# A change to a kernel

A Trainium2 kernel in Tile for eight cores. Each change is traced through the code before it is run; then its result is given, and at the end why.

## The inputs

From the reference program:

~~~python
kernel_name = 'mk_flamingo_gated_d1_seqx_r8_8a1ce5'
~~~

The reference program's inputs, by name, type and shape, before any split over the cores:

~~~text
x: bfloat16 [128, 64, 128]
ctx_1024: bfloat16 [128, 64, 128]
g_xattn: bfloat16 [1]
g_ffn: bfloat16 [1]
L0_xattn_Wq: bfloat16 [128, 128]
L0_xattn_Wk: bfloat16 [128, 128]
L0_xattn_Wv: bfloat16 [128, 128]
L0_xattn_Wp: bfloat16 [128, 128]
L0_xattn_bp: bfloat16 [128]
L0_ffn_gate_kernel: bfloat16 [128, 8]
L0_ffn_w0_kernel: bfloat16 [8, 128, 256]
L0_ffn_w1_kernel: bfloat16 [8, 128, 256]
L0_ffn_wo_kernel: bfloat16 [8, 256, 128]
~~~

## The kernel

This version passes the check below.

~~~python
import numpy as np
import ml_dtypes
from concourse import mybir
F32 = mybir.dt.float32
BF16 = mybir.dt.bfloat16
AF = mybir.ActivationFunctionType
OP = mybir.AluOpType
AX = mybir.AxisListType
NE = 8
def input_shard_spec():
    eight = ("core_a", "core_b", "hbm")
    return {"x": (eight, None, None), "ctx_1024": (eight, None, None)}
def _consts():
    pos = np.arange(64, dtype=np.float64)
    theta = 1.0 / 10000.0 ** (2.0 * np.arange(64) / 128.0)
    ang = pos[:, None] * theta[None, :]
    c = np.repeat(np.cos(ang), 2, axis=1)
    s = np.repeat(np.sin(ang), 2, axis=1)
    s[:, 0::2] *= -1.0
    feat = np.stack([c.T, s.T], axis=1).reshape(128, 128)
    tok = np.tile(np.stack([c, s], axis=1).reshape(64, 256), (2, 1))
    mask = np.zeros((128, 4, 64))
    for p in range(128):
        mask[p, (p % 32) // 8, :] = 1.0
    mask = np.ascontiguousarray(mask.reshape(128, 256).astype(ml_dtypes.bfloat16)).view(np.float32)
    f32 = np.concatenate([mask, feat, tok], axis=1).astype(np.float32)
    sel = np.zeros((128, 8, 128))
    for n in range(8):
        sel[n, n, :] = 1.0
    eye = np.eye(128)
    cen = (eye - 1.0 / 128.0).astype(ml_dtypes.bfloat16)
    return eye.astype(ml_dtypes.bfloat16), cen, sel.reshape(128, 1024).astype(ml_dtypes.bfloat16), f32
BIAS = (18500, 14700, 3000, 900)
ABIAS = (5900, 1500, 5100, 5800)
PBIAS = (27000, -900, 2700, 24600)
VBIAS = (10400, 2500, 3600, 2800)
WARM = 1.6
FILL = 0.0
RATE = 1.05
OWED = 100
CREDIT = 600
FILL_TO = 8000
KP = (0, 1, 2)
VP = (0, 1, 2, 3)
PB = {(0, 3), (0, 4), (0, 6), (0, 7), (1, 1), (1, 2), (1, 3), (2, 1), (2, 4), (2, 5), (2, 6), (3, 3)}
ENGINES = ("PE", "ACT", "DVE", "POOL", "SP")
LIMIT = {"s": 3, "a": 2, "b": 2, "o": 1, "gl": 4, "prod": 4, "xs": 3, "h1s": 3}
SAB = ("s", "a", "b")
class _Plan:
    def __init__(self):
        self.ops, self.writer, self.readers, self.kind, self.release = [], {}, {}, {}, {}
        self.bias, self.now_bias, self.warm, self.cols = [], 0, WARM, []
    def val(self, name, *kinds):
        self.kind[name] = kinds
    def at(self, name, t):
        self.release[name] = t
    def op(self, engines, fn, r=(), w=(), lat=0, heavy=0, cols=None):
        self.bias.append(self.now_bias)
        k = len(self.ops)
        engines = dict(engines)
        self.cols.append(cols if cols is not None else 1.2 * engines.get("PE", 0))
        if self.warm and "PE" in engines:
            engines["PE"] = int(engines["PE"] / self.warm)
        self.ops.append((engines, fn, tuple(r), tuple(w), lat, heavy))
        for n in r:
            self.readers.setdefault(n, []).append(k)
        for n in w:
            self.writer.setdefault(n, []).append(k)
    @staticmethod
    def gap(a, b):
        if a == b:
            return 0 if a == "PE" else 60
        return 205 if a == "PE" else 155
    def run(self, noise=None):
        n = len(self.ops)
        preds = [set() for _ in range(n)]
        for k, (_, _, r, w, _, _) in enumerate(self.ops):
            for name in r:
                preds[k].update(p for p in self.writer.get(name, ()) if p != k)
        succ = [[] for _ in range(n)]
        for k in range(n):
            for p in preds[k]:
                succ[p].append(k)
        cost = [max(o[5], min(o[0].values())) for o in self.ops]
        rank = [None] * n
        order, seen = [], [len(p) for p in preds]
        stack = [k for k in range(n) if not seen[k]]
        while stack:
            k = stack.pop()
            order.append(k)
            for j in succ[k]:
                seen[j] -= 1
                if not seen[j]:
                    stack.append(j)
        assert len(order) == n, [self.ops[k][2:4] for k in range(n) if seen[k]]
        for k in reversed(order):
            rank[k] = cost[k] + self.ops[k][4] + max([rank[j] + 150 for j in succ[k]], default=0)
        rank = [x + b for x, b in zip(rank, self.bias)]
        free = {e: 0 for e in ENGINES}
        used = {k: 0 for k in LIMIT}
        end, eng, done = [None] * n, [None] * n, []
        left = {name: len(v) for name, v in self.readers.items()}
        live, frees = set(), []
        wait = [len(p) for p in preds]
        ready = []
        def arrive(k):
            t = max([self.release.get(x, 0) for x in self.ops[k][2]], default=0)
            ready.append((k, t))
        for k in range(n):
            if not wait[k]:
                arrive(k)
        now, starts = 0, []
        while len(done) < n:
            for f in [f for f in frees if f[0] <= now]:
                used[f[1]] -= 1
                frees.remove(f)
            nxt, pick = None, None
            for k, rel in ready:
                engines, _, r, w, _, _ = self.ops[k]
                new, need, blocked = [], {}, False
                for x in w:
                    if x in self.kind and x not in live:
                        c = next((c for c in self.kind[x] if used[c] + need.get(c, 0) < LIMIT[c]), None)
                        blocked |= c is None
                        need[c] = need.get(c, 0) + 1
                        new.append((x, c))
                best = None
                for e, c in engines.items():
                    t = rel
                    for p in preds[k]:
                        t = max(t, end[p] + self.ops[p][4] + self.gap(eng[p], e))
                    fin = max(t, free[e], now) + c
                    if best is None or fin < best[0]:
                        best = (fin, e, c, max(t, free[e]))
                _, e, c, t = best
                if t <= now and not blocked:
                    key = (rank[k], -c)
                    if pick is None or key > pick[0]:
                        pick = (key, k, e, c, new)
                elif t > now and (nxt is None or t < nxt):
                    nxt = t
            if pick is None:
                later = [f[0] for f in frees]
                cand = [t for t in later + [nxt] if t is not None]
                assert cand, ("stuck", now, used, [x for x in live if left[x]], [self.ops[k][2:4] for k, _ in ready])
                now = min(cand)
                continue
            _, k, e, cost_, new = pick
            ready = [x for x in ready if x[0] != k]
            for x, c in new:
                live.add(x)
                used[c] += 1
                self.kind[x] = (c,)
            end[k], eng[k], free[e] = now + cost_, e, now + cost_
            starts.append((now, k, e))
            done.append(k)
            for x in self.ops[k][2]:
                left[x] -= 1
                if not left[x] and x in self.kind:
                    frees.append((end[k] + 150, self.kind[x][0]))
            for j in succ[k]:
                wait[j] -= 1
                if not wait[j]:
                    arrive(j)
        self.makespan = max(end)
        return starts
    def emit(self, starts, filler, until):
        last, owed = 0, 0.0
        for t, k, e in starts:
            if e == "PE" and t < until:
                owed += RATE * (t - last)
                n = max(0, int((t - last) / 66 + FILL) if t > 6000 else int((t - last - 60) / 130))
                n = max(n, int((owed - OWED) / 128)) if t > 6000 else n
                filler(n)
                owed -= 128 * n
            self.ops[k][1](e)
            if e == "PE":
                c = self.ops[k][0][e]
                owed = max(owed + RATE * c - self.cols[k], -CREDIT)
                last = t + c
def kernel(tc, ins, outs):
    nc = tc.nc
    out = outs[0]
    eye_np, cen_np, sel_np, f32_np = _consts()
    c_eye = nc.inline_tensor(eye_np, name="c_eye")
    c_cen = nc.inline_tensor(cen_np, name="c_cen")
    c_sel = nc.inline_tensor(sel_np, name="c_sel")
    c_f32 = nc.inline_tensor(f32_np, name="c_f32")
    NF = f32_np.shape[1]
    xv = ins["x"][:, :, :].flatten_outer_dims().rearrange("(h g p i) e -> h p g (i e)", h=2, g=2, i=2)
    cv = ins["ctx_1024"][:, :, :].flatten_outer_dims().rearrange("(h g p i) e -> h p g (i e)", h=2, g=2, i=2)
    with (
        tc.sbuf_pool(name="const", bufs=1) as cp,
        tc.sbuf_pool(name="act", bufs=1) as ap_,
        tc.sbuf_pool(name="work", bufs=4) as wk,
        tc.psum_pool(name="ps_s", bufs=3) as pss,
        tc.psum_pool(name="ps_a", bufs=2) as psa,
        tc.psum_pool(name="ps_b", bufs=2) as psb,
        tc.psum_pool(name="ps_o", bufs=1) as pso,
    ):
        x_in = [cp.tile([128, 4, 128], BF16, name=f"x_in{h}") for h in range(2)]
        ctx_in = [cp.tile([128, 4, 128], BF16, name=f"ctx_in{h}") for h in range(2)]
        ident = cp.tile([128, 128], BF16, name="ident")
        cen = cp.tile([128, 128], BF16, name="cen")
        sel8 = cp.tile([128, 8, 128], BF16, name="sel8")
        cf = cp.tile([128, NF], F32, name="cf")
        wload = [cp.tile([128, 128], BF16, name=f"wload{i}") for i in range(4)]
        gsc = cp.tile([128, 2], BF16, name="gsc")
        bpl = cp.tile([1, 128], BF16, name="bpl")
        gate = cp.tile([128, 8], BF16, name="gate")
        w0 = cp.tile([128, 8, 256], BF16, name="w0")
        w1 = cp.tile([128, 8, 256], BF16, name="w1")
        wo = cp.tile([128, 8, 2, 128], BF16, name="wo")
        gi = lambda t: t[:].rearrange("p (g i) e -> p g (i e)", i=2)
        nc.sync.dma_start(out=gi(x_in[0]), in_=xv[0])
        nc.scalar.dma_start(out=gi(ctx_in[0]), in_=cv[0])
        nc.sync.dma_start(out=ident[:], in_=c_eye[:, :])
        nc.scalar.dma_start(out=wload[1][:], in_=ins["L0_xattn_Wk"][:, :])
        nc.sync.dma_start(out=wload[0][:], in_=ins["L0_xattn_Wq"][:, :])
        nc.scalar.dma_start(out=cf[:, 0:256], in_=c_f32[:, 0:256])
        nc.sync.dma_start(out=wload[2][:], in_=ins["L0_xattn_Wv"][:, :])
        nc.scalar.preload_act_table_set("exp_and_others")
        nc.sync.dma_start(out=cf[:, 256:512], in_=c_f32[:, 256:512])
        nc.sync.dma_start(out=gi(ctx_in[1]), in_=cv[1])
        nc.sync.dma_start(out=gi(x_in[1]), in_=xv[1])
        nc.sync.dma_start(out=gsc[:, 0:1], in_=ins["g_xattn"][:].unsqueeze(0).to_broadcast([128, 1]))
        nc.sync.dma_start(out=gsc[:, 1:2], in_=ins["g_ffn"][:].unsqueeze(0).to_broadcast([128, 1]))
        nc.sync.dma_start(out=wload[3][:], in_=ins["L0_xattn_Wp"][:, :])
        nc.sync.dma_start(out=gate[:], in_=ins["L0_ffn_gate_kernel"][:, :])
        nc.sync.dma_start(out=cen[:], in_=c_cen[:, :])
        nc.sync.dma_start(out=bpl[:], in_=ins["L0_xattn_bp"][:].unsqueeze(0))
        nc.sync.dma_start(out=sel8[:].rearrange("p n m -> p (n m)"), in_=c_sel[:, :])
        nc.sync.dma_start(out=w0[:], in_=ins["L0_ffn_w0_kernel"][:, :, :].rearrange("n e h -> e n h"))
        nc.sync.dma_start(out=w1[:], in_=ins["L0_ffn_w1_kernel"][:, :, :].rearrange("n e h -> e n h"))
        nc.sync.dma_start(
            out=wo[:].rearrange("p n c e -> p n (c e)"),
            in_=ins["L0_ffn_wo_kernel"][:, :, :].rearrange("n (p c) e -> p n (c e)", c=2))
        msk = cf[:, 0:128].bitcast(BF16).rearrange("p (m q) -> p m q", m=4)
        ctab = cf[:, 128:256].rearrange("p (s q) -> p s q", s=2)
        vtab = cf[:, 256:512]
        ones1 = cp.tile([2, 128], BF16, name="ones1")
        mhalf = cp.tile([128, 4], F32, name="mhalf")
        vflat = [ap_.tile([128, 576], BF16, name=f"vblk{h}") for h in range(4)]
        vblk = [v[:].rearrange("p (a b c d) -> p a b c d", a=2, b=16, c=2) for v in vflat]
        th = cp.tile([128, 2], F32, name="th")
        thh = cp.tile([128, 1], F32, name="thh")
        Q4 = range(4)
        qt = lambda nm, shp, dt: [ap_.tile(shp, dt, name=f"{nm}{q}") for q in Q4]
        xT = qt("xT", [128, 256], BF16)
        xn = qt("xn", [128, 2, 128], BF16)
        xnT = qt("xnT", [128, 2, 128], BF16)
        qT = qt("qT", [128, 256], BF16)
        ctxT = qt("ctxT", [128, 256], BF16)
        kk = qt("kk", [128, 2, 256], BF16)
        vv = qt("vv", [128, 2, 2, 128], BF16)
        vvs = qt("vvs", [128, 2, 2, 128], BF16)
        kks = qt("kks", [128, 2, 256], BF16)
        qexp = qt("qexp", [128, 4, 4, 64], BF16)
        kT = qt("kT", [128, 256], BF16)
        pts = [[ap_.tile([128, 2, 2, 4, 64], BF16, name=f"pt{q}_{g}") for g in range(2)] for q in Q4]
        rec = qt("rec", [128, 16, 2], F32)
        attn = qt("attn", [128, 2, 128], BF16)
        aT = qt("aT", [128, 256], BF16)
        x1 = qt("x1", [128, 2, 128], F32)
        x2 = qt("x2", [128, 2, 128], BF16)
        x2T = qt("x2T", [128, 256], BF16)
        wTr = qt("wTr", [128, 256], BF16)
        wB = qt("wB", [128, 8, 256], BF16)
        res = qt("res", [128, 2, 128], BF16)
        every = qt("every", [128, 8, 256], BF16)
        st1, st2 = qt("st1", [128, 2, 6], F32), qt("st2", [128, 2, 6], F32)
        mv1, mv2 = qt("mv1", [128, 2, 2], F32), qt("mv2", [128, 2, 2], F32)
        ve1, ve2 = qt("ve1", [128, 2], F32), qt("ve2", [128, 2], F32)
        rs1, rs2 = qt("rs1", [128, 2], F32), qt("rs2", [128, 2], F32)
        top, ss = qt("top", [128, 2, 8], F32), qt("ss", [128, 2, 1], F32)
        uu, sel, tt = qt("uu", [128, 2, 8], F32), qt("sel", [128, 2, 8], F32), qt("tt", [128, 2, 8], F32)
        ww = qt("ww", [128, 2, 128], BF16)
        wd = [nc.dram_tensor(f"wd{q}", [8, 256], BF16) for q in Q4]
        wall = [cp.tile([128, 128], BF16, name=f"wall{i}") for i in range(3)]
        wallv = cp.tile([128, 256], BF16, name="wallv")
        gcc = cp.tile([128, 2, 8], BF16, name="gcc")
        gc_f = cp.tile([128, 8], F32, name="gc_f")
        wpg_f = cp.tile([128, 8], F32, name="wpg_f")
        wpr = cp.tile([128, 136], BF16, name="wpr")
        wpg_lo = cp.tile([128, 8], BF16, name="wpg_lo")
        idg = cp.tile([128, 136], BF16, name="idg")
        bpr = cp.tile([2, 136], BF16, name="bpr")
        bps = cp.tile([1, 128], BF16, name="bps")
        bpc = cp.tile([128, 2], BF16, name="bpc")
        bg = cp.tile([2, 8], F32, name="bg")
        plan = _Plan()
        EN_ = {"DVE": nc.vector, "POOL": nc.gpsimd}
        op, val, at = plan.op, plan.val, plan.at
        T = {}
        pools = {"s": pss, "a": psa, "b": psb, "o": pso}
        def bank(name, shape, dt):
            if name not in T:
                (k,) = plan.kind[name]
                T[name] = pools[k].tile(shape, dt, name=k)
            return T[name]
        def work(name, shape, dt):
            if name not in T:
                T[name] = wk.tile(shape, dt, name=plan.kind[name][0])
            return T[name]
        def copy(e, out, in_):
            if e == "ACT":
                return nc.scalar.copy(out, in_)
            return nc.vector.tensor_copy(out=out, in_=in_)
        def vset(q):
            nc.vector.memset(vflat[q][:].bitcast(F32), 0.0)
            for b in range(2):
                nc.vector.memset(vblk[q][64 * b : 64 * b + 64, :, :, b, 8:9], 1.0)
        sw = lambda a: a.rearrange("p (m t) -> p m t", t=2)
        xt = lambda src, q: [src[q // 2][:, 2 * (q % 2) + i, :] for i in range(2)]
        def transp(name, srcs):
            p = bank(name, [128, 2, 128], BF16)
            for i, s in enumerate(srcs):
                nc.tensor.transpose(p[0 : s.free_size(), i, :], s, ident[:])
        def wtr(i):
            nc.tensor.transpose(bank(f"ptw{i}", [128, 2, 128], BF16)[:, 0, :], wload[i][:], ident[:])
        for nm, t in (("inx01", 11020), ("ident", 11700), ("ctx01", 11600), ("Wk", 12050), ("Wq", 12300), ("cfa", 12800),
                      ("Wv", 13000), ("cfb", 13600), ("ctx23", 14000), ("inx23", 14400), ("g", 14800), ("Wp", 15300),
                      ("gate", 15600), ("cen", 16100), ("bpl", 16300), ("sel8", 16700), ("w0", 18600), ("w1", 20200), ("wo", 21800)):
            at(nm, t - 8700)
        xs_ = {0: "inx01", 1: "inx01", 2: "inx23", 3: "inx23"}
        cs_ = {0: "ctx01", 1: "ctx01", 2: "ctx23", 3: "ctx23"}
        for q in Q4:
            op({"DVE": 350}, lambda e, q=q: vset(q), w=[f"vset{q}"])
        def ev(name, n):
            return {"ACT": int(51 + 0.833 * n), "DVE": int(66 + 0.52 * n)}
        val("ptw0", "s", "a", "b"), val("ptw1", "s", "a", "b"), val("ptw2", "s", "a", "b"), val("ptw3", "s", "a", "b")
        op({"PE": 107}, lambda e: wtr(1), r=["Wk", "ident"], w=["ptw1"])
        def f(e):
            p = T["ptw1"][:, 0, :]
            copy(e, wall[1][:], p)
            for t in range(2):
                copy(e, sw(wall[2][:])[:, :, t], sw(p)[:, :, 1 - t])
        op({"ACT": 370, "DVE": 393}, f, r=["ptw1"], w=["wallk"])
        op({"PE": 107}, lambda e: wtr(0), r=["Wq", "ident"], w=["ptw0"])
        op(ev("", 128), lambda e: copy(e, wall[0][:], T["ptw0"][:, 0, :]), r=["ptw0"], w=["wallq"])
        op({"PE": 107}, lambda e: wtr(2), r=["Wv", "ident"], w=["ptw2"])
        def f(e):
            p = T["ptw2"][:, 0, :]
            copy(e, wallv[:, 0:128], p)
            for t in range(2):
                copy(e, sw(wallv[:, 128:256])[:, :, t], sw(p)[:, :, 1 - t])
        op({"ACT": 370, "DVE": 393}, f, r=["ptw2"], w=["wallv"])
        def f(e):
            nc.scalar.activation(th[:], gsc[:], AF.Tanh)
            nc.scalar.mul(thh[:], th[:, 1:2], 0.5)
        op({"ACT": 300}, f, r=["g"], w=["th"])
        op({"PE": 107}, lambda e: wtr(3), r=["Wp", "ident"], w=["ptw3"])
        def f(e):
            if e == "ACT":
                nc.scalar.mul(wpr[:, 0:128], T["ptw3"][:, 0, :], th[:, 0:1])
            else:
                nc.vector.tensor_scalar(out=wpr[:, 0:128], in0=T["ptw3"][:, 0, :], scalar1=th[:, 0:1], scalar2=None, op0=OP.mult)
        op({"ACT": 251, "DVE": 200}, f, r=["ptw3", "th"], w=["wpr"])
        val("pg", "s"), val("pg2", "s"), val("pb1", "s"), val("pb2", "s")
        op({"PE": 30}, lambda e: nc.tensor.matmul(bank("pg", [128, 8], F32)[:], lhsT=cen[:], rhs=gate[:], start=True, stop=True),
           r=["cen", "gate"], w=["pg"])
        def f(e):
            nc.vector.tensor_copy(out=gc_f[:], in_=T["pg"][:])
            nc.vector.tensor_copy(out=gcc[:, 0, :], in_=gc_f[:])
            nc.vector.tensor_tensor(out=gcc[:, 1, :], in0=gc_f[:], in1=gcc[:, 0, :], op=OP.subtract)
        op({"DVE": 480}, f, r=["pg"], w=["gcc"])
        def f(e):
            p = bank("pg2", [128, 8], F32)
            for r in range(2):
                nc.tensor.matmul(p[:], lhsT=wload[3][:], rhs=gcc[:, r, :], start=(r == 0), stop=(r == 1))
        op({"PE": 60}, f, r=["gcc", "Wp"], w=["pg2"])
        def f(e):
            nc.vector.tensor_scalar(out=wpg_f[:], in0=T["pg2"][:], scalar1=th[:, 0:1], scalar2=None, op0=OP.mult)
            nc.vector.tensor_copy(out=wpr[:, 128:136], in_=wpg_f[:])
            nc.vector.tensor_tensor(out=wpg_lo[:], in0=wpg_f[:], in1=wpr[:, 128:136], op=OP.subtract)
        op({"DVE": 540}, f, r=["pg2", "th"], w=["wpg"])
        def f(e):
            nc.gpsimd.tensor_copy(out=idg[:, 0:128], in_=ident[:])
            nc.gpsimd.tensor_copy(out=idg[:, 128:136], in_=gcc[:, 0, :])
        op({"POOL": 400}, f, r=["gcc", "ident"], w=["idg"])
        op({"DVE": 163}, lambda e: nc.vector.tensor_scalar(out=bps[:], in0=bpl[:], scalar1=th[0:1, 0:1], scalar2=None, op0=OP.mult),
           r=["bpl", "th"], w=["bps"])
        op({"PE": 90}, lambda e: nc.tensor.transpose(bank("pb1", [128, 128], BF16)[:, 0:1], bps[:], ident[0:1, 0:1]),
           r=["bps", "ident"], w=["pb1"])
        def f(e):
            nc.vector.memset(bpc[:], 0.0)
            nc.vector.memset(bpr[:], 0.0)
            nc.vector.memset(ones1[:], 1.0)
            nc.vector.tensor_copy(out=bpr[0:1, 0:128], in_=bps[:])
            nc.vector.tensor_copy(out=bpc[:, 0:1], in_=T["pb1"][:, 0:1])
        op({"DVE": 480}, f, r=["pb1", "bps"], w=["bpc"])
        def f(e):
            p = bank("pb2", [2, 8], F32)
            for r in range(2):
                nc.tensor.matmul(p[:], lhsT=bpc[:], rhs=gcc[:, r, :], start=(r == 0), stop=(r == 1))
        op({"PE": 30}, f, r=["bpc", "gcc"], w=["pb2"])
        def f(e):
            nc.vector.tensor_copy(out=bg[:], in_=T["pb2"][:])
            nc.vector.tensor_copy(out=bpr[0:1, 128:136], in_=bg[0:1, :])
        op({"DVE": 210}, f, r=["pb2"], w=["bpr"])
        def front(q):
            def f(e):
                if q == 0:
                    nc.vector.memset(mhalf[:], -0.5)
                x = xt(x_in, q)
                for j in range(2):
                    nc.vector.bn_stats(out=st1[q][:, j, :], in_=x[j])
                for j in range(2):
                    nc.vector.bn_aggr(out=mv1[q][:, j, :], in_=st1[q][:, j, :])
                nc.vector.tensor_scalar(out=ve1[q][:], in0=mv1[q][:, :, 1], scalar1=1e-5, scalar2=None, op0=OP.add)
            op({"DVE": 720}, f, r=[xs_[q]], w=[f"mv1{q}"])
            op({"POOL": 664}, lambda e: nc.gpsimd.tensor_tensor(out=rs1[q][:], in0=ve1[q][:], in1=mhalf[:, 0:2], op=OP.pow),
               r=[f"mv1{q}"], w=[f"rs1{q}"])
            def f(e):
                x = xt(x_in, q)
                for j in range(2):
                    EN_[e].tensor_scalar(
                        out=xn[q][:, j, :], in0=x[j], scalar1=mv1[q][:, j, 0:1], scalar2=rs1[q][:, j : j + 1],
                        op0=OP.subtract, op1=OP.mult)
            op({"DVE": 446, "POOL": 1540}, f, r=[f"rs1{q}"], w=[f"xn{q}"])
            val(f"pxn{q}", *SAB)
            op({"PE": 214}, lambda e: transp(f"pxn{q}", [xn[q][:, j, :] for j in range(2)]), r=[f"xn{q}", "ident"], w=[f"pxn{q}"])
            op(ev("", 256), lambda e: copy(e, xnT[q][:], T[f"pxn{q}"][:]), r=[f"pxn{q}"], w=[f"xnT{q}"])
            val(f"pq{q}", *SAB)
            op({"PE": 213}, lambda e: nc.tensor.matmul(
                bank(f"pq{q}", [128, 256], F32)[:], lhsT=wall[0][:], rhs=xnT[q][:].rearrange("e i p -> e p i"), start=True, stop=True),
               r=[f"xnT{q}", "wallq"], w=[f"pq{q}"])
            op({"ACT": 264, "DVE": 335}, lambda e: copy(e, qT[q][:], T[f"pq{q}"][:]), r=[f"pq{q}"], w=[f"qT{q}"])
            op({"DVE": 600}, lambda e: nc.vector.tensor_tensor(
                out=qexp[q][:], in0=qT[q][:].rearrange("p (b q) -> p b q", q=64).unsqueeze(2).to_broadcast([128, 4, 4, 64]),
                in1=msk.unsqueeze(1).to_broadcast([128, 4, 4, 64]), op=OP.mult), r=[f"qT{q}", "cfa"], w=[f"qexp{q}"])
            val(f"pc{q}", *SAB)
            op({"PE": 214}, lambda e: transp(f"pc{q}", xt(ctx_in, q)), r=[cs_[q], "ident"], w=[f"pc{q}"])
            nat = lambda dst, p: (dst[:].rearrange("e (p i) -> e i p", i=2), p[:])
            op(ev("", 256), lambda e: copy(e, *nat(ctxT[q], T[f"pc{q}"])), r=[f"pc{q}"], w=[f"ctxT{q}"])
            val(f"pk{q}", *SAB)
            def f(e):
                p = bank(f"pk{q}", [128, 2, 256], F32)
                for r in range(2):
                    nc.tensor.matmul(p[:, r, :], lhsT=wall[1 + r][:], rhs=ctxT[q][:], start=True, stop=True)
            op({"PE": 426}, f, r=[f"ctxT{q}", "wallk"], w=[f"pk{q}"])
            kv = lambda a: a[:].rearrange("p s (b q) -> p s b q", q=64)
            if q in KP:
                op({"ACT": 478}, lambda e: nc.scalar.copy(kks[q][:], T[f"pk{q}"][:]), r=[f"pk{q}"], w=[f"kks{q}"])
                op({"POOL": 1107}, lambda e: nc.gpsimd.tensor_tensor(
                    out=kv(kk[q]), in0=kv(kks[q]), in1=ctab.unsqueeze(2).to_broadcast([128, 2, 4, 64]), op=OP.mult),
                   r=[f"kks{q}", "cfa"], w=[f"kk{q}"])
            else:
                op({"DVE": 602}, lambda e: nc.vector.tensor_tensor(
                    out=kv(kk[q]), in0=kv(T[f"pk{q}"]), in1=ctab.unsqueeze(2).to_broadcast([128, 2, 4, 64]), op=OP.mult),
                   r=[f"pk{q}", "cfa"], w=[f"kk{q}"])
            op({"DVE": 202, "POOL": 623}, lambda e: (nc.vector if e == "DVE" else nc.gpsimd).tensor_tensor(
                out=kT[q][:], in0=kk[q][:, 0, :], in1=kk[q][:, 1, :], op=OP.add), r=[f"kk{q}"], w=[f"kT{q}"])
            val(f"pv{q}", *SAB)
            plan.now_bias = VBIAS[q]
            def f(e):
                p = bank(f"pv{q}", [128, 2, 256], F32)
                for t in range(2):
                    nc.tensor.matmul(p[:, t, :], lhsT=ctxT[q][:, 128 * t : 128 * t + 128], rhs=wallv[:], start=True, stop=True)
            op({"PE": 426}, f, r=[f"ctxT{q}", "wallv"], w=[f"pv{q}"])
            va = lambda a: a[:].rearrange("p t s f -> p t (s f)")
            if q in VP:
                op({"ACT": 478}, lambda e: nc.scalar.copy(va(vvs[q]), T[f"pv{q}"][:]), r=[f"pv{q}"], w=[f"vvs{q}"])
                op({"POOL": 1107}, lambda e: nc.gpsimd.tensor_tensor(
                    out=va(vv[q]), in0=va(vvs[q]), in1=vtab.unsqueeze(1).to_broadcast([128, 2, 256]), op=OP.mult),
                   r=[f"vvs{q}", "cfb"], w=[f"vv{q}"])
            else:
                op({"DVE": 602}, lambda e: nc.vector.tensor_tensor(
                    out=va(vv[q]), in0=T[f"pv{q}"][:], in1=vtab.unsqueeze(1).to_broadcast([128, 2, 256]), op=OP.mult),
                   r=[f"pv{q}", "cfb"], w=[f"vv{q}"])
            for b in range(2):
                ps = slice(64 * b, 64 * b + 64)
                op({"DVE": 202, "POOL": 623}, lambda e, b=b, ps=ps: (nc.vector if e == "DVE" else nc.gpsimd).tensor_tensor(
                    out=vblk[q][ps, :, :, b, 0:8],
                    in0=vv[q][ps, :, 0, :].rearrange("p t (h d) -> p t h d", d=8),
                    in1=vv[q][ps, :, 1, :].rearrange("p t (h d) -> p t h d", d=8), op=OP.add),
                   r=[f"vv{q}", f"vset{q}"], w=[f"vblk{q}"])
            val(f"pxt{q}", "s")
            op({"PE": 214}, lambda e: transp(f"pxt{q}", xt(x_in, q)), r=[xs_[q], "ident", f"pt{q}0"], w=[f"pxt{q}"])
            op(ev("", 256), lambda e: copy(e, *nat(xT[q], T[f"pxt{q}"])), r=[f"pxt{q}"], w=[f"xT{q}"])
        def attention(q):
            for gp in range(2):
                val(f"sa{q}{gp}", "a"), val(f"sb{q}{gp}", "b")
                def f(e, gp=gp):
                    sc = [bank(f"s{'ab'[g]}{q}{gp}", [128, 2, 4, 64], F32) for g in range(2)]
                    for s in range(2):
                        for b in range(2):
                            for g in range(2):
                                gg, bt = 2 * gp + g, 2 * s + b
                                nc.tensor.matmul(
                                    sc[g][64 * b : 64 * b + 64, s, :, :],
                                    lhsT=kT[q][32 * gg : 32 * gg + 32, 64 * bt : 64 * bt + 64],
                                    rhs=qexp[q][32 * gg : 32 * gg + 32, bt, :, :],
                                    start=True, stop=True, skip_group_check=True)
                op({"PE": 430}, f, cols=512, r=[f"kT{q}", f"qexp{q}"], w=[f"sa{q}{gp}", f"sb{q}{gp}", "scm"])
                for g in range(2):
                    op({"ACT": 478}, lambda e, g=g, gp=gp: nc.scalar.activation(
                        pts[q][gp][:, g], T[f"s{'ab'[g]}{q}{gp}"][:], AF.Exp, scale=float(1.0 / np.sqrt(8.0))),
                       r=[f"s{'ab'[g]}{q}{gp}"], w=[f"pt{q}{gp}"])
            val(f"ov{q}", "s")
            for hh in range(2):
                def f(e, hh=hh):
                    ovt = bank(f"ov{q}", [128, 512], F32)
                    ov = ovt[:, 0:288].rearrange("p (h b d) -> p h b d", h=16, b=2)
                    for hd in range(8 * hh, 8 * hh + 8):
                        for s in range(2):
                            nc.tensor.matmul(
                                ov[64 * s : 64 * s + 64, hd, :, :],
                                lhsT=pts[q][hd // 8][:, (hd // 4) % 2, s, hd % 4, :],
                                rhs=vblk[q][:, s, hd, :, :], start=True, stop=True, skip_group_check=True)
                op({"PE": 850}, f, cols=288, r=[f"pt{q}{hh}", f"vblk{q}"] + ([f"ovx{q}"] if hh else []), w=[f"ov{q}"] + ([] if hh else [f"ovx{q}"]))
            def f(e):
                ov = T[f"ov{q}"][:, 0:288].rearrange("p (h b d) -> p h b d", h=16, b=2)
                nc.vector.reciprocal(out=rec[q][:], in_=ov[:, :, :, 8])
                nc.vector.tensor_tensor(
                    out=attn[q][:].rearrange("p b (h d) -> p h b d", d=8), in0=ov[:, :, :, 0:8],
                    in1=rec[q][:].unsqueeze(3).to_broadcast([128, 16, 2, 8]), op=OP.mult)
            op({"DVE": 730}, f, r=[f"ov{q}"], w=[f"attn{q}"])
        def post(q):
            val(f"pat{q}", "s")
            op({"PE": 214}, lambda e: transp(f"pat{q}", [attn[q][:, b, :] for b in range(2)]), r=[f"attn{q}"], w=[f"pat{q}", f"patm{q}"])
            op(ev("", 256), lambda e: copy(
                e, aT[q][:].rearrange("f (s b q) -> f b s q", s=2, b=2),
                T[f"pat{q}"][:].rearrange("f b (s q) -> f b s q", s=2)), r=[f"pat{q}"], w=[f"aT{q}"])
            val(f"pp{q}", "s")
            def f(e):
                pp = bank(f"pp{q}", [128, 2, 136], F32)
                mm = nc.tensor.matmul
                for i in range(2):
                    o, ol, lx = pp[:, i, :], pp[:, i, 128:136], xT[q][:, i::2]
                    mm(o, lhsT=lx, rhs=idg[:], start=(i == 0), stop=False, skip_group_check=True)
                    mm(ol, lhsT=lx, rhs=gcc[:, 1, :], start=False, stop=False, skip_group_check=True)
                    mm(o, lhsT=ones1[:], rhs=bpr[:], start=False, stop=False, skip_group_check=True)
            op({"PE": 500}, f, cols=288, r=[f"xT{q}", "idg", "gcc", "bpr", "bpc", "wpr", "wpg", f"patm{q}"], w=[f"pp{q}", f"ppx{q}"])
            def f(e):
                pp = T[f"pp{q}"]
                mm = nc.tensor.matmul
                for i in range(2):
                    o, ol, la = pp[:, i, :], pp[:, i, 128:136], aT[q][:, i::2]
                    mm(o, lhsT=la, rhs=wpr[:], start=False, stop=False, skip_group_check=True)
                    mm(ol, lhsT=la, rhs=wpg_lo[:], start=False, stop=(i == 1), skip_group_check=True)
            op({"PE": 260}, f, r=[f"ppx{q}", f"aT{q}", "wpr", "wpg"], w=[f"pp{q}"])
            def f(e):
                xo = T[f"pp{q}"][:, :, 0:128]
                for i in range(2):
                    nc.vector.bn_stats(out=st2[q][:, i, :], in_=xo[:, i, :])
                for i in range(2):
                    nc.vector.bn_aggr(out=mv2[q][:, i, :], in_=st2[q][:, i, :])
                nc.vector.tensor_scalar(out=ve2[q][:], in0=mv2[q][:, :, 1], scalar1=1e-5, scalar2=None, op0=OP.add)
            op({"DVE": 740}, f, r=[f"pp{q}"], w=[f"mv2{q}"])
            op({"POOL": 664}, lambda e: nc.gpsimd.tensor_tensor(out=rs2[q][:], in0=ve2[q][:], in1=mhalf[:, 0:2], op=OP.pow),
               r=[f"mv2{q}"], w=[f"rs2{q}"])
            op({"ACT": 264, "DVE": 335}, lambda e: copy(e, x1[q][:], T[f"pp{q}"][:, :, 0:128]), r=[f"pp{q}"], w=[f"x1{q}"])
            def f(e):
                lg = T[f"pp{q}"][:, :, 128:136]
                bc = lambda a: a.to_broadcast([128, 2, 8])
                for i in range(2):
                    nc.vector.max(out=top[q][:, i, :], in_=lg[:, i, :])
                nc.vector.tensor_tensor(out=sel[q][:], in0=lg, in1=bc(top[q][:, :, 1:2]), op=OP.is_ge)
                nc.vector.tensor_tensor(out=ss[q][:], in0=top[q][:, :, 0:1], in1=top[q][:, :, 1:2], op=OP.add)
                nc.vector.scalar_tensor_tensor(out=uu[q][:], in0=bc(ss[q][:]), scalar=-0.5, in1=lg, op0=OP.mult, op1=OP.add)
            op({"DVE": 530}, f, r=[f"pp{q}"], w=[f"uu{q}"])
            def f(e):
                for i in range(2):
                    EN_[e].tensor_scalar(
                        out=x2[q][:, i, :], in0=x1[q][:, i, :], scalar1=mv2[q][:, i, 0:1], scalar2=rs2[q][:, i : i + 1],
                        op0=OP.subtract, op1=OP.mult)
            op({"DVE": 512, "POOL": 1540}, f, r=[f"x1{q}", f"rs2{q}"], w=[f"x2{q}"])
            def f(e):
                for i in range(2):
                    nc.scalar.activation(tt[q][:, i, :], uu[q][:, i, :], AF.Tanh, scale=rs2[q][:, i : i + 1])
            op({"ACT": 386}, f, r=[f"uu{q}", f"rs2{q}"], w=[f"tt{q}"])
            op({"DVE": 85}, lambda e: nc.vector.scalar_tensor_tensor(
                out=ww[q][:, :, 0:8], in0=tt[q][:], scalar=1.0, in1=sel[q][:], op0=OP.add, op1=OP.mult), r=[f"tt{q}"], w=[f"ww{q}"])
            val(f"px2{q}", "s")
            op({"PE": 214}, lambda e: transp(f"px2{q}", [x2[q][:, i, :] for i in range(2)]), r=[f"x2{q}"], w=[f"px2{q}"])
            op(ev("", 256), lambda e: copy(e, x2T[q][:], T[f"px2{q}"][:].rearrange("e i p -> e (i p)")), r=[f"px2{q}"], w=[f"x2T{q}"])
            val(f"pw{q}", "s")
            op({"PE": 214}, lambda e: transp(f"pw{q}", [ww[q][:, i, 0 : 8 if q else 128] for i in range(2)]), r=[f"ww{q}"], w=[f"pw{q}"])
            def f(e):
                np_ = 8 if q else 128
                src = T[f"pw{q}"][0:np_].rearrange("e i p -> e (i p)")
                if e == "ACT":
                    nc.scalar.mul(wTr[q][0:np_, :], src, thh[0:np_, :])
                else:
                    nc.vector.tensor_scalar(out=wTr[q][0:np_, :], in0=src, scalar1=thh[0:np_, :], scalar2=None, op0=OP.mult)
            op({"ACT": 358, "DVE": 260}, f, r=[f"pw{q}", "th"], w=[f"wTr{q}"])
            if q > 0:
                op({"SP": 600}, lambda e: nc.sync.dma_start(out=wd[q][:, :], in_=wTr[q][0:8, :]), r=[f"wTr{q}"], w=[f"wd{q}"], lat=1700)
                op({"SP": 600}, lambda e: nc.sync.dma_start(
                    out=wB[q][:].rearrange("p n t -> p (n t)"),
                    in_=wd[q][:, :].rearrange("n t -> (n t)").unsqueeze(0).to_broadcast([128, 2048])),
                   r=[f"wd{q}"], w=[f"wB{q}{n}" for n in range(0, 8, 2)], lat=3300)
        def moe(q):
            val(f"acc{q}", "o")
            for n in range(NE):
                i = f"{q}{n}"
                if n % 2 == 0:
                    val(f"xs{i}", "xs")
                    def f(e, n=n, i=i):
                        xs = work(f"xs{i}", [128, 2, 256], BF16)
                        xb = x2T[q][:].unsqueeze(1).to_broadcast([128, 2, 256])
                        src = T[f"wb{i}"][:] if e == "DVE" else wB[q][:, n : n + 2, :]
                        (nc.vector if e == "DVE" else nc.gpsimd).tensor_tensor(out=xs[:], in0=src, in1=xb, op=OP.mult)
                    if q == 0:
                        val(f"wb{i}", "s")
                        def g(e, n=n, i=i):
                            pb = bank(f"wb{i}", [128, 2, 256], F32)
                            for r in range(2):
                                nc.tensor.matmul(pb[:, r, :], lhsT=sel8[:, n + r, :], rhs=wTr[q][:], start=True, stop=True)
                        op({"PE": 426}, g, r=[f"wTr{q}", "sel8"], w=[f"wb{i}"])
                        if n < 4:
                            op({"DVE": 602}, f, r=[f"wb{i}", f"x2T{q}"], w=[f"xs{i}"])
                        else:
                            op({"ACT": 478}, lambda e, n=n, i=i: nc.scalar.copy(wB[q][:, n : n + 2, :], T[f"wb{i}"][:]),
                               r=[f"wb{i}"], w=[f"wB{i}"])
                    if q > 0 or n >= 4:
                        op({"POOL": 1107}, f, r=[f"wB{i}", f"x2T{q}"], w=[f"xs{i}"])
                val(f"h0{i}", "a"), val(f"h1{i}", "b"), val(f"gl{i}", "gl"), val(f"prod{i}", "prod")
                xsn = f"xs{q}{n - n % 2}"
                def f(e, n=n, i=i):
                    a = bank(f"h0{i}", [128, 2, 256], F32)
                    for c in range(2):
                        nc.tensor.matmul(a[:, c, :], lhsT=w0[:, n, c::2], rhs=x2T[q][:], start=True, stop=True)
                op({"PE": 270}, f, r=[f"x2T{q}", "w0", "scm"], w=[f"h0{i}"])
                op({"ACT": 478}, lambda e, i=i: nc.scalar.activation(work(f"gl{i}", [128, 2, 256], BF16)[:], T[f"h0{i}"][:], AF.Silu),
                   r=[f"h0{i}", "silu"], w=[f"gl{i}"])
                def f(e, n=n, i=i, xsn=xsn):
                    b = bank(f"h1{i}", [128, 2, 256], F32)
                    for c in range(2):
                        nc.tensor.matmul(b[:, c, :], lhsT=w1[:, n, c::2], rhs=T[xsn][:, n % 2, :], start=True, stop=True)
                op({"PE": 270}, f, r=[xsn, "w1", "scm"], w=[f"h1{i}"])
                if (q, n) in PB:
                    val(f"h1s{i}", "h1s")
                    op({"ACT": 478}, lambda e, i=i: nc.scalar.copy(work(f"h1s{i}", [128, 2, 256], BF16)[:], T[f"h1{i}"][:]),
                       r=[f"h1{i}"], w=[f"h1s{i}"])
                    op({"POOL": 1107, "DVE": 331}, lambda e, i=i: EN_[e].tensor_tensor(
                        out=work(f"prod{i}", [128, 2, 256], BF16)[:], in0=T[f"h1s{i}"][:], in1=T[f"gl{i}"][:], op=OP.mult),
                       r=[f"h1s{i}", f"gl{i}"], w=[f"prod{i}"])
                else:
                    op({"DVE": 602}, lambda e, i=i: nc.vector.tensor_tensor(
                        out=work(f"prod{i}", [128, 2, 256], BF16)[:], in0=T[f"h1{i}"][:], in1=T[f"gl{i}"][:], op=OP.mult),
                       r=[f"h1{i}", f"gl{i}"], w=[f"prod{i}"])
                def f(e, n=n, i=i):
                    acc = bank(f"acc{q}", [128, 2, 128], F32)
                    prod = T[f"prod{i}"]
                    for c in range(2):
                        for k in range(2):
                            nc.tensor.matmul(
                                acc[:, k, :], lhsT=prod[:, c, 128 * k : 128 * k + 128], rhs=wo[:, n, c, :],
                                start=(n == 0 and c == 0 and k == 0), stop=(n == 7 and c == 1 and k == 1),
                                skip_group_check=True)
                op({"PE": 265}, f, r=[f"prod{i}", "wo"] + ([f"o{q}{n - 1}"] if n else [f"o{q - 1}7"] if q else []), heavy=650, w=[f"acc{q}", f"o{i}"])
            op({"DVE": 335}, lambda e: nc.vector.tensor_tensor(out=res[q][:], in0=T[f"acc{q}"][:], in1=x1[q][:], op=OP.add),
               r=[f"acc{q}", f"x1{q}"], w=[f"res{q}"], lat=2000)
        for q in Q4:
            plan.now_bias = BIAS[q]
            front(q)
            plan.now_bias = ABIAS[q]
            attention(q)
        plan.now_bias = 0
        op({"ACT": 1283}, lambda e: None, r=[f"pt{q}{g}" for q in Q4 for g in range(2)], w=["silu"])
        for q in Q4:
            plan.now_bias = PBIAS[q]
            post(q)
            plan.now_bias, plan.warm = 0, 0
            moe(q)
            plan.warm = WARM
        starts = plan.run()
        dum = cp.tile([128, 128], BF16, name="dum")
        idle = pso.tile([128, 128], F32, name="o")
        def filler(n):
            for _ in range(n):
                nc.tensor.matmul(idle[:], lhsT=dum[:], rhs=dum[:], start=True, stop=True, skip_group_check=True)
        EN = mybir.EngineType
        with tc.manual_schedule(engines={EN.PE, EN.Activation, EN.DVE, EN.Pool}):
            nc.vector.memset(dum[:], 1.0)
            nc.vector.memset(ww[0][:].rearrange("p a b -> p (a b)").bitcast(F32), 0.0)
            plan.emit(starts, filler, next(t for t, k, e in starts if "silu" in plan.ops[k][3]) + FILL_TO)
        ov_ = out[:, :, :].flatten_outer_dims().rearrange("(r q p i) e -> q p r (i e)", r=8, q=4, i=2)
        with tc.collective(replica_groups=[list(range(8))], shared_outs=[e[:] for e in every], sems=4) as cc:
            incs = []
            for q in range(4):
                incs.append(cc.remote_dma_broadcast_einops(
                    every[q][:], res[q][:].rearrange("p j e -> p (j e)"),
                    remote_sem=cc.sems[q], repeat="R p f -> S p R f"))
            for q in range(4):
                cc.wait_inc(cc.sems[q], incs[q], acquire=[every[q][:]])
        for q in range(4):
            for k, eng in enumerate((nc.sync, nc.scalar)):
                eng.dma_start(out=ov_[q][:, 4 * k : 4 * k + 4, :], in_=every[q][:, 4 * k : 4 * k + 4, :])
~~~

## The check

Each version is built for the chip and then run in the instruction-level simulator with its race detector on. The run must end, and the outputs must be finite and agree with the reference within bounds. A version can fail by a data race, a semaphore race, a deadlock, NaN or inf, wrong values, a read of memory that it has not written, or a refusal by the build. The simulator fills memory that was never written with NaN and refuses most reads of bytes that still belong to an earlier tile. Tile gives a tile its slot at its first write; tiles of one tag take their slots in the order in which the code first writes them, while other ready work may be reordered; a deadlock over slots is found when the kernel is built. The race detector takes semaphore waits and drains, with what follows from them, as order. Queue order serves between TensorE's matmuls and transposes, except in the row-tile case below; on another engine it does not order a compute instruction's write after an earlier compute instruction's read, whatever the distance. It also counts as data races, when nothing orders them, two engines on one PSUM bank and 32-partition quadrant, reads included; two matmuls from different row tiles of one tiling mode into one bank and quadrant; and two Pool instructions in which different Q7 cores both read or both write the same 16 partitions, the cores being counted from each operand's start partition. A wait on an engine's compute instruction covers its earlier compute instructions. Most reads of SBUF or PSUM bytes last written under another tensor's name are refused, padding included.

## Change 1, to the kernel above

~~~diff
--- before.py
+++ after.py
@@ -36,8 +36,8 @@
 VBIAS = (10400, 2500, 3600, 2800)
 WARM = 1.6
 FILL = 0.0
-RATE = 1.05
-OWED = 100
+RATE = 1.0
+OWED = 200
 CREDIT = 600
 FILL_TO = 8000
 KP = (0, 1, 2)
~~~

### Trace

1. The diff has one hunk. `RATE = 1.05` becomes `RATE = 1.0`, and `OWED = 100` becomes `OWED = 200`. Both names are read only in `_Plan.emit`. They touch no tile, bank, tag, shape or semaphore directly. They alter the argument `n` passed to `filler(n)`, which is the number of dummy matmuls into `idle`.

2. Does either constant reach the plan itself? `plan.run()` computes `starts` from `cost`, `rank`, `LIMIT`, `gap` and `release`; neither `RATE` nor `OWED` occurs in it. The order of operations, the engine choices and the kind assigned in `self.kind[x] = (c,)` therefore stay as they were. `silu` keeps its time, so `until` is unchanged too.

3. Arithmetic in `emit`. First PE op: `last = 0`, `owed = 0.0`. Releases are 11700 - 8700 = 3000 for ident and 11600 - 8700 = 2900 for ctx01, so with the 107-cost transposes the first PE start is near 3000. There `t > 6000` is false, so `n = max(0, int((3000 - 60) / 130))` = 22, with no use of the constants in that branch. `owed` becomes 3000 - 128*22 = 184, against 3150 - 2816 = 334 before. Both are finite floats, and `n` is an int.

4. A middle trip with t > 6000: take a gap of 200 ns and owed of 100 before it. New: owed = 300, `int(200 / 66 + 0)` = 3, `int((300 - 200) / 128)` = 0, n = 3. Old: owed = 310, `int(210/128)` = 1, n = 3. With gap 0 and owed 400, new gives `int(200/128)` = 1 and old gives 2. Can n be negative? The first line takes `max(0, ...)` and the second `max(n, ...)`, so it stays at 0 or above. `range(n)` is legal for any such value.

5. The last trips: past `until`, the condition `t < until` is false, so no filler is emitted and `last`/`owed` change without effect. After a PE op, `owed = max(owed + RATE * c - self.cols[k], -CREDIT)` is bounded below by -600. A lower RATE makes owed smaller, so the new version emits the same or mostly fewer fillers; a debt not paid early could shift one filler to a later op.

6. Does any real operation depend on a filler having run? `idle = pso.tile([128, 128], F32, name="o")` is written only by the filler matmuls and read by nothing. `dum` is written once by `nc.vector.memset(dum[:], 1.0)` before emit, and is read by fillers as both operands. Its bytes are under its own name. If no filler ran, `idle` would have no first write, but step 3 gives 22 fillers at the first PE op regardless of the constants, so it does get its slot.

7. Pool `ps_o` has bufs=1, and `acc{q}` is also kind "o" with name "o". Question: can a filler come after the first write of `acc0`, which would write a tile whose slot has passed to acc0? `until` is the silu start + 8000. acc0 is first written by the q=0, n=0 wo matmul, which needs prod00, which needs gl00, which needs `silu`. The chain after silu: 1283 for the op, Silu activation 478, prod 331 to 1107, then PE. That is around 2.5 to 3 µs after silu at the earliest, unless post(0) is late, so acc0 may be first written before `until`, with fillers between.

8. Follow that suspicion. If acc0's first write lay before the last filler, the filler would write `idle` after its slot had to be released, while acc0 waits for that release: a cycle in a fixed PE order. That turns on the positions where n > 0 among PE ops between acc0's first write and `until`. Here `heavy=650` and `PBIAS` of q=0 (27000) shape the start, and the plan's full timing cannot be formed by hand.

9. Does the change make such a filler newly appear? In that span the gap term `int((t - last) / 66)` does not use the constants, so any PE idle gap of 66 ns or more gives a filler in both versions. PE idle gaps of that size over several µs are near certain in the old version, which passes; hence either acc0 starts after `until`, or such fillers are accepted with `idle` and acc0 sharing one bank. In the first case no new filler can reach it, since `t < until` bounds both versions. In the second, real acc matmuls with `start=False` would be hit by a filler's `start=True` clearing the bank's bits, which would already give wrong sums.

10. Race side: fewer matmuls on PE into `idle` only. All fillers are TensorE, full 128 rows, in one tile read by no other engine. Queue order covers writes between them. The shifted timings alter no semaphore-carried data dependency between the real operations, since those come from real tile accesses. The order of PE's real instructions is unchanged under `manual_schedule`.

11. Weighing: only the count of dummy matmuls changes, with the clock-gate warmth (HAM) as the thing affected. The riskiest access is a filler placed near acc0's first write; `if e == "PE" and t < until` closes it equally for both constants. The forecast is a pass, with possibly different run time.

Verdict before the run: it passes the check (chance of passing: 96 in 100).

### Result

The version passed the check.

## Why change 1 passed

A near version deadlocked:

~~~text
concourse.bass_interp.DeadlockException: Deadlock detected!
Tile o_1037 (needed by I-1038, InstMatmult from kernel.py::649) is waiting for a slot of tag 'o' (without tag= or offset=, a tile's tag is its name) of pool 'ps_o' (bufs=1); all of that tag's slots are held by o_325.
If the tiles on a line above must be live at the same time, raise bufs= for their tag or give some of them another tag.
Core 0, ins I-1039, InstMatmult from kernel.py::649 deadlocked waiting for instruction I-1038, InstMatmult from kernel.py::649 to start in instruction I-1039
[cut]
~~~

From that version to this one:

~~~diff
--- before.py
+++ after.py
@@ -37,6 +37,6 @@
 WARM = 1.6
 FILL = 0.0
-RATE = 1.4
-OWED = 100
+RATE = 1.0
+OWED = 200
 CREDIT = 600
 FILL_TO = 8000
~~~

The risk is a dummy matmul placed after `acc0`'s first write. `idle` and every `acc{q}` are tiles named `o` in `ps_o`, whose `bufs=1` gives one slot, and `manual_schedule` fixes PE order. `acc0` can take the slot only once `idle` is released, after the last filler. A filler emitted behind `acc0`'s first matmul waits on PE behind an instruction that is waiting for that filler.

The near version shows this: `o_1037` waits for the slot held by `o_325`. They are `acc0` and `idle`: `bank` creates `acc0` just before its matmul, `idle` exists before the emission, and only the filler count differs from a version that builds. Neither constant enters `plan.run()`, so real-operation order and `until` are identical. That run therefore places `acc0`'s first write before `until`. At 1.4 with 100, debt made `int((owed - OWED) / 128)` reach 1 or more at a later PE operation.

In this version, `owed += RATE * (t - last)` and the recredit `RATE * c` grow more slowly, and the threshold is 200. Since it built, no PE operation between that write and `until` got a filler: the idle-gap term was 0 there too, and debt stayed under 328. The one-slot rule is in the code and the message. A build-time deadlock reaches no chip.

The trace in hindsight. Step 8 named the cycle that decides it, but step 9's dismissal of it was faulty.

Step 9: "either acc0 starts after `until`, or such fillers are accepted" is false. The near version puts `acc0` before `until` and deadlocks on such a filler; the passing versions emit none there. Its "PE idle gaps of that size over several µs are near certain" was a guess; in that span none reached 66.

Step 11: "closes it equally for both constants" is false. The near version had the same `t < until` and deadlocked; the debt term decides.

Step 7: "prod 331 to 1107" is false for expert 0: (0, 0) is not in `PB`, so the cost is DVE 602.

Step 3: the 107-cost transposes are not the first PE work, since they wait for weights released at 3350 or later. A context transpose of cost 214 is first, still at 3000, so the 22 fillers stand.

The pass settles the filler that step 5 feared might shift later.

To carry over. When a change tunes how many filler matmuls are emitted in a fixed PE order, check that none falls after the first write of a tile sharing the filler tile's only slot; a time cutoff alone does not ensure it.
